# A change to a kernel

A Trainium2 kernel in raw Bass. Each change is traced through the code before it is run; then its result is given, and at the end why.

## The inputs

From the reference program:

~~~python
kernel_name = 'mk_flamingo_gated_d2_seqx_r8_5703f4'
~~~

The reference program's inputs, by name, type and shape:

~~~text
x: float32 [2, 512, 128]
ctx_768: float32 [2, 154, 96]
mask_BxS2_bk0: bool [2, 154]
g_xattn: float32 [2]
g_ffn: float32 [2]
L0_xattn_ln_x_g: float32 [96]
L0_xattn_ln_x_b: float32 [96]
L0_xattn_ln_l_g: float32 [128]
L0_xattn_ln_l_b: float32 [128]
L0_xattn_qn_g: float32 [64]
L0_xattn_kn_g: float32 [64]
L0_xattn_Wq: float32 [128, 128]
L0_xattn_Wkv: float32 [256, 96]
L0_xattn_Wlkv: float32 [256, 128]
L0_xattn_Wo: float32 [128, 128]
L0_xattn_bo: float32 [128]
L0_ffn_Wr: float32 [128, 8]
L0_ffn_Wg: float32 [8, 128, 512]
L0_ffn_Wu: float32 [8, 128, 512]
L0_ffn_Wd: float32 [8, 512, 128]
L1_xattn_wq: float32 [128, 128]
L1_xattn_bq: float32 [128]
L1_xattn_wk: float32 [96, 128]
L1_xattn_bk: float32 [128]
L1_xattn_wv: float32 [96, 128]
L1_xattn_bv: float32 [128]
L1_xattn_wo: float32 [128, 128]
L1_xattn_bo: float32 [128]
L1_ffn_Ws1: float32 [128, 512]
L1_ffn_bs1: float32 [512]
L1_ffn_Ws2: float32 [256, 128]
L1_ffn_bs2: float32 [128]
L1_ffn_We1: float32 [12, 128, 768]
L1_ffn_be1: float32 [12, 768]
L1_ffn_We2: float32 [12, 384, 128]
L1_ffn_be2: float32 [12, 128]
L1_ffn_Wr: float32 [128, 12]
L1_ffn_br: float32 [12]
~~~

## The kernel

This version passes the check below. Parts that the changes do not touch are left out, as marked.

~~~python
import math
from contextlib import ExitStack
import concourse.bass as bass
from concourse import mybir
from concourse.alu_op_type import AluOpType as ALU
ACT = mybir.ActivationFunctionType
AX = mybir.AxisListType
F32 = mybir.dt.float32
F32R = mybir.dt.float32r
U8 = mybir.dt.uint8
I32 = mybir.dt.int32
P = 128
B, S, D = 2, 512, 128
T = B * S // P
TB = S // P
N = B * S
CK, DC = 154, 96
KR = CK - P
H0, HD0 = 2, 64
H1, HD1 = 16, 8
G1 = 4
E0, E1 = 8, 12
# ... lines 23 to 29 left out
COLS = 512
class Layer:
# ... lines 32 to 36 left out
        self.all_experts = experts + (1 if shared_blocks else 0)
# ... lines 38 to 42 left out
    def last_steps(self):
        return self.steps + 2 * self.shared_blocks
def flamingo(nc, A, out):
    with ExitStack() as ctx:
        def sb(name, shape, dt=F32):
            return ctx.enter_context(nc.sbuf_tensor(name, shape, dt))
        def sem(name):
            return ctx.enter_context(nc.semaphore(name))
        xres = sb("xres", [P, T, D])
        z = sb("z", [P, T, D])
        zT = sb("zT", [P, N])
# ... lines 54 to 58 left out
        half = sb("half", [P, 32])
# ... lines 60 to 62 left out
        rstd = sb("rstd", [P, T])
# ... lines 64 to 69 left out
        rT = sb("rT", [DC, 4, P])
# ... lines 71 to 77 left out
        b1 = sb("b1", [P, 4, D])
# ... lines 79 to 87 left out
        woT = sb("woT", [P, P])
        w1 = sb("w1", [P, 2, P])
        w1c = sb("w1c", [DC, 2, P])
# ... lines 91 to 99 left out
        ckv = sb("ckv", [P, 4, 2 * P])
# ... lines 101 to 104 left out
        stage = sb("stage", [P, 6144])
        q_s = sb("q_s", [P, 4096], F32R)
        k_a = sb("k_a", [P, 5120], F32R)
        k_b = sb("k_b", [P, 1024], F32R)
        v_a = sb("v_a", [P, 4352])
        v_b = sb("v_b", [P, 1280])
# ... lines 111 to 127 left out
        yT = free[:, 2 * N:3 * N]
# ... lines 129 to 132 left out
        ps = ctx.enter_context(nc.psum_tensor("ps", [P, BANKS, COLS], F32))
        dve_link, act_link, pool_link = sem("dve_link"), sem("act_link"), sem("pool_link")
        x_in, ctx_in, w0_in, vec_in, w1_in = (sem(n) for n in ("x_in", "ctx_in", "w0_in", "vec_in", "w1_in"))
        const_ready, zeroed = sem("const_ready"), sem("zeroed")
        var_ready, rstd_ready, z_ready, zT_psum, zT_ready = (
            sem(n) for n in ("var_ready", "rstd_ready", "z_ready", "zT_psum", "zT_ready"))
        gate_ready = sem("gate_ready")
        wT_psum, wT_ready, cT_psum, cT_ready, cz_ready = (
            sem(n) for n in ("wT_psum", "wT_ready", "cT_psum", "cT_ready", "cz_ready"))
        proj_psum, proj_used, cproj_psum, cproj_used = (
            sem(n) for n in ("proj_psum", "proj_used", "cproj_psum", "cproj_used"))
        ss_ready, rn_ready = sem("ss_ready"), sem("rn_ready")
# ... lines 145 to 152 stand in the diff
        shift_staged, shift_psum, shift_ready = sem("shift_staged"), sem("shift_psum"), sem("shift_ready")
        scores_ready, probs_ready, pv_done = sem("scores_ready"), sem("probs_ready"), sem("pv_done")
        oT_ready, o_psum, res_ready = sem("oT_ready"), sem("o_psum"), sem("res_ready")
        route_psum, gap_ready, e_ready, comb_staged, comb_psum, comb_ready = (
            sem(n) for n in ("route_psum", "gap_ready", "e_ready", "comb_staged", "comb_psum", "comb_ready"))
        y_turned, y_added, out_done = sem("y_turned"), sem("y_added"), sem("out_done")
        ffn_sem = [{n: sem(f"{n}_{i}") for n in (
            "w_in_a", "w_in_b", "w_high", "up_split", "w_split", "g_ready", "u_ready", "act_ready", "hid_ready", "hh_ready",
            "hl_ready", "down_done", "y_used", "y_summed", "c_ready", "c_copied")} for i in range(2)]
        HEAD_START = {"hid_ready": 1, "hl_ready": 2, "down_done": 2, "y_used": 2, "c_copied": 2}
        LAYERS = [Layer(E0, 4, ACT.Silu, 0), Layer(E1, 3, ACT.Gelu, 2)]
# ... lines 164 to 167 left out
            def do(ins, wait=True):
                count[0] += 1
                ins.then_inc(link, 1)
                if wait:
                    eng.wait_ge(link, count[0])
# ... lines 173 to 178 left out
        k_b0 = k_b[:, :].rearrange("p (s b h k) -> p s b h k", s=2, b=B, h=H0)
        v_a0 = v_a[:, 0:2560].rearrange("p (t h c) -> p t h c", h=H0, c=P)
        v_b0 = v_b[:, 0:512].rearrange("p (b h c) -> p b h c", b=B, h=H0)
        st_q1 = stage[:, 0:4096].rearrange("p (t h c) -> p t h c", t=T, h=H1)
        st_k1 = stage[:, 4096:6144].rearrange("p (m h c) -> p m h c", m=4, h=H1)
        q_s1 = q_s[:, :].rearrange("p (g n) -> p g n", g=G1)
        k_a1 = k_a[:, 0:4096].rearrange("p (b g j k) -> p b g j k", b=B, g=G1, j=4)
        k_b1 = k_b[:, :].rearrange("p (b g k) -> p b g k", b=B, g=G1)
# ... lines 187 to 193 stand in the diff
        @block.sync
        def _(sp):
            x_rows = A["x"].rearrange("b (t p) d -> p (b t) d", p=P)
            sp.dma_start(xres[:, :, :], x_rows).then_inc(x_in, 16)
            sp.dma_start(ctx_rows[:, 0:2, :], A["ctx_768"][:, 0:P, :].rearrange("b p c -> p b c")).then_inc(ctx_in, 16)
            sp.dma_start(ctx_rows[0:KR, 2:4, :],
                         A["ctx_768"][:, P:CK, :].rearrange("b p c -> p b c")).then_inc(ctx_in, 16)
            for dst, src in (
# ... lines 202 to 205 left out
                sp.dma_start(dst, src).then_inc(w0_in, 16)
            for dst, src in (
# ... lines 208 to 217 left out
                sp.dma_start(dst, src).then_inc(vec_in, 16)
            sp.wait_ge(const_ready, 1)
            for b in range(B):
                sp.dma_start(mcol8[:, b:b + 1], A["mask_BxS2_bk0"][b, 0:P].unsqueeze(1)).then_inc(vec_in, 16)
# ... lines 222 to 224 left out
            def expert_loads(layer, e, b):
                into = ffn_sem[layer][("w_in_a", "w_in_b")[b]]
                w = LAYERS[layer].blocks * P
                if layer == 0:
                    srcs = [A["L0_ffn_Wg"][e, :, :].rearrange("a p n -> p (a n)"),
                            A["L0_ffn_Wu"][e, :, :].rearrange("a p n -> p (a n)")]
                    sp.dma_start(raw[:, b, 0:w], srcs[0]).then_inc(into, 16)
                    sp.dma_start(raw[:, b, w:2 * w], srcs[1]).then_inc(into, 16)
                    down = A["L0_ffn_Wd"][e, :, :]
                else:
                    sp.dma_start(raw[:, b, 0:2 * w], A["L1_ffn_We1"][e, :, :].rearrange("a p n -> p (a n)")).then_inc(into, 32)
# ... lines 236 to 252 stand in the diff
                    (w1c[:, 0, :], A["L1_xattn_wk"]), (w1c[:, 1, :], A["L1_xattn_wv"]),
                    (b1[:, 0, :], A["L1_xattn_bq"].partition_broadcast(P)),
                    (b1[:, 1, :], A["L1_xattn_bk"].partition_broadcast(P)),
                    (b1[:, 2, :], A["L1_xattn_bv"].partition_broadcast(P)),
                    (b1[:, 3, :], A["L1_xattn_bo"].partition_broadcast(P)),
# ... lines 258 to 260 left out
                    (beR[72:76, :], A["L1_ffn_bs1"].rearrange("(c n) -> c n", n=P)),
                    (be2[0:E1, :], A["L1_ffn_be2"]), (be2[LO:LO + E1, :], A["L1_ffn_be2"]),
# ... lines 263 to 269 stand in the diff
                         A["L1_ffn_Ws2"].rearrange("(c p) n -> p c n", p=P)).then_inc(ffn_sem[1]["w_in_a"], 16)
            for m in range(2):
                sp.wait_ge(y_added, 2 + m + 1)
                sp.dma_start(out.rearrange("b (t p) d -> p (b t) d", p=P)[:, 4 * m:4 * m + 4, :],
                             xres[:, 4 * m:4 * m + 4, :]).then_inc(out_done, 16)
            sp.wait_ge(out_done, 32)
        N_W0, N_VEC, N_W1 = 4 * 16, (11 + 6) * 16, 16 * 16
        def turned_to0(i):
            if i < 4:
                part, packed = divmod(i, 2)
# ... lines 280 to 283 left out
            part, h = divmod(r - 2, 2)
            return k_a0[:, part, b, h, P:5 * P].rearrange("p (a k) -> p a k", a=4)
        def turned_from0(i, a):
            if i < 4:
                part, packed = divmod(i, 2)
# ... lines 289 to 293 left out
            part, h = divmod(r - 2, 2)
# ... lines 295 to 299 left out
        def row_scores1(pe, t):
            b = t // TB
            pe.wait_ge(q1_turned, t + 1)
# ... lines 303 to 317 left out
        def _(pool):
# ... lines 319 to 322 left out
            pool.memset(half[:, :], -0.5).then_inc(const_ready, 1)
# ... lines 324 to 326 left out
            pool.memset(comb_st[:, :, :], 0.0).then_inc(zeroed, 1)
            pool.memset(cT[:, 2:4, :], 0.0).then_inc(zeroed, 1)
            pool.memset(rT[:, 2:4, :], 0.0).then_inc(zeroed, 1)
            for q in ffn_sem:
                for name, count in HEAD_START.items():
                    pool.sem_inc(q[name], count)
            def power(count, dst, exponents, x=None):
                pool.wait_ge(var_ready, count)
                pool.tensor_tensor(dst, dst if x is None else x, exponents, ALU.pow).then_inc(rstd_ready, 1)
# ... lines 336 to 338 left out
            for x in (hh, hl):
                pool.memset(x[:, :, :].bitcast(F32), 0.0).then_inc(zeroed, 1)
            pool.memset(v_a[:, 0:2560], 1.0).then_inc(zeroed, 1)
            pool.memset(v_b[:, :], 0.0).then_inc(zeroed, 1)
# ... lines 343 to 358 left out
            for j in range(4):
                rows = pad1[32 * j:32 * j + 32, :]
                do(pool.affine_select(out=rows, in_=rows, compare_op=ALU.is_ge, fill=-BIG, base=KR - 1,
# ... lines 362 to 367 stand in the diff
                    w = 2 * blocks * P
                    pool.wait_ge(q[("w_in_a", "w_in_b")[b]], 48 * (k + 1))
                    pool.tensor_tensor(wh[:, b, 0:w], raw[:, b, 0:w], zero[:, 0:1].broadcast_to([P, w]), ALU.add)\
                        .then_inc(q["w_high"], 1)
                    if layer == 1:
                        cols = slice(6 * e, 6 * e + 2 * blocks) if isinstance(e, int) else bass.ds(6 * e, 6)
# ... lines 374 to 377 left out
                def split_down(e, b, blocks):
                    cols = slice(2 * blocks * P, 3 * blocks * P)
                    pool.tensor_tensor(wh[:, b, cols], raw[:, b, cols], zero[:, 0:1].broadcast_to([P, blocks * P]),
                                       ALU.add).then_inc(q["w_high"], 1)
# ... lines 382 to 384 left out
                    pool.tensor_tensor(wl[:, b, cols], raw[:, b, cols], wh[:, b, cols].bitcast(F32),
                                       ALU.subtract).then_inc(q["w_split"], 1)
                def add_y(m, n):
                    pool.wait_ge(q["y_used"], m + 3)
                    pool.wait_ge(q["y_summed"], m + 1)
                    part = yT[:, n * COLS:(n + 1) * COLS]
                    pool.tensor_tensor(part, part, ytmp[:, n, :], ALU.add).then_inc(q["y_summed"], 1)
                if layer == 1:
                    pool.wait_ge(beT_ready, 1)
                    pool.wait_ge(ffn_sem[0]["down_done"], LAYERS[0].pairs * LAYERS[0].steps + 2)
# ... lines 395 to 421 left out
            def gap_exponential(count):
                pool.wait_ge(gap_ready, count)
# ... lines 424 to 445 stand in the diff
            def copy(dst, src):
                return act.activation(dst, src, ACT.Copy)
            def gate(layer, k, s, last):
                L, q = LAYERS[layer], ffn_sem[layer]
# ... lines 450 to 462 left out
            def ffn(layer):
                L, q = LAYERS[layer], ffn_sem[layer]
                def high(k, s, last):
                    u, j, blocks = L.place(s, last)
                    g = L.steps * k + s
                    act.wait_ge(q["hid_ready"], g + 2)
                    act.wait_ge(q["down_done"], g + 1)
                    copy(hh[:, s % 2, :], ps[:, 2 + s % 4, :]).then_inc(q["hh_ready"], 1)
                    if j == 0:
                        m, n = 4 * k + u, u % 2
                        act.wait_ge(q["c_ready"], m + 1)
                        act.wait_ge(q["y_used"], m + 1)
                        copy(cbs[:, n, :], ps[:, 6 + n, :]).then_inc(q["c_copied"], 1)
                with act.Fori(0, L.pairs - 1) as k:
                    for s in range(L.steps):
                        high(k, s, False)
                        gate(layer, k, s + 2, False)
                k = L.pairs - 1
                for s in range(L.last_steps()):
                    high(k, s, True)
                    if s + 2 < L.last_steps():
                        gate(layer, k, s + 2, True)
            def exponentials(units, base, bias_of, between):
                for u in range(units):
# ... lines 487 to 489 left out
                    if u >= 4:
                        act.wait_ge(pv_done, base + u - 3)
                    act.activation(probs[:, u % 4, :], ps[:, u % 4, :], ACT.Exp, bias=bias_of(u))\
                        .then_inc(probs_ready, 1)
            def turned_tokens(index, m, bank, parts):
                act.wait_ge(zT_psum, 2 * index + m + 1)
                cols = slice(m * COLS, (m + 1) * COLS)
                copy(zT[:, cols], ps[:, bank, :]).then_inc(zT_ready, 1)
                if parts:
                    copy(zh[:, cols], ps[:, bank, :]).then_inc(zh_ready, 1)
            def combine_columns(count):
                for m in range(2):
                    act.wait_ge(comb_psum, count + m + 1)
                    copy(combT[:, m * COLS:(m + 1) * COLS], ps[:, OWN[m], :]).then_inc(comb_ready, 1)
# ... lines 504 to 508 left out
            copy(woT[:, :], ps[:, 3, 2 * P:3 * P]).then_inc(wT_ready, 1)
            act.wait_ge(cT_psum, 1)
            act.wait_ge(zeroed, 3)
# ... lines 512 to 523 left out
            for m in range(2):
                act.wait_ge(zT_psum, m + 1)
                act.activation(zT[:, m * COLS:(m + 1) * COLS], ps[:, m, :], ACT.Identity,
                               scale=colv[:, 0:1], bias=colv[:, 1:2]).then_inc(zT_ready, 1)
# ... lines 528 to 531 left out
            for t in range(T):
                act.wait_ge(proj_psum, t + 1)
                copy(qkv[:, t, :], ps[:, t % 4, 0:3 * P]).then_inc(proj_used, 1)
            act.wait_ge(zeroed, 7)
# ... lines 536 to 541 left out
            for b in range(B):
                copy(v_a0[:, 5 * b, :, 0:HD0], ckv[:, b, P:2 * P].rearrange("p (h c) -> p h c", h=H0))
                for h in range(H0):
                    rows = slice(64 * h, 64 * h + 64)
                    last = copy(v_b0[rows, b, h, 0:HD0], ckv[rows, 2 + b, P + HD0 * h:P + HD0 * h + HD0])
            last.then_inc(kv_ready, 1)
            for i in range(16):
                if i in BY_DVE:
                    continue
                act.wait_ge(turn_psum, i + 1)
                copy(turned_to0(i), turned_bank0(i)).then_inc(turned_a, 1)
            for m in range(2):
                act.wait_ge(shift_psum, m + 1)
                copy(combT[:, m * COLS:(m + 1) * COLS], ps[:, m, :]).then_inc(shift_ready, 1)
            def bias0(u):
                b, r = divmod(u, 11)
                if r == 0:
                    return mcol[:, 2 + b:3 + b]
# ... lines 560 to 570 stand in the diff
                copy(q_s1[:, :, t * P:(t + 1) * P], ps[:, 6 if done is q1_turned else 7, :]
                     .rearrange("p (g k) -> p g k", g=G1)).then_inc(done, 1)
            for t in range(T + 1):
                if t < T:
                    act.wait_ge(q1_turn_psum, t + 1)
                    queries(q1_turned, t)
# ... lines 577 to 586 left out
            for m in range(2):
                act.wait_ge(yinit_psum, m + 1)
                copy(yT[:, m * COLS:(m + 1) * COLS], ps[:, OWN[m], :]).then_inc(y_init, 1)
            ffn(1)
        @block.tensor
        def _(pe):
            def turn(dst, src, rows=P):
                return pe.transpose(dst, src, ident[0:rows, 0:rows])
            def up(layer, k, s, last):
                L, q = LAYERS[layer], ffn_sem[layer]
# ... lines 597 to 604 left out
                cols = slice(n * COLS, (n + 1) * COLS)
                for bank, at, done in ((s % 2, layer, "g_ready"), (2 + s % 4, 1 - layer, "u_ready")):
                    w = slice((at * blocks + j) * P, (at * blocks + j + 1) * P)
                    pe.matmul(ps[:, bank, :], wl[:, b, w], zh[:, cols], start=True, stop=False)
# ... lines 609 to 614 stand in the diff
            def ffn(layer):
                L, q = LAYERS[layer], ffn_sem[layer]
                def spread(m, e, b, n):
                    if n == 0:
                        pe.wait_ge(q["w_split"], e + 1)
                    pe.wait_ge(q["y_used"], m + 1)
                    pe.matmul(ps[:, 6 + n, :], selp[:, b, :], combT[:, n * COLS:(n + 1) * COLS],
                              start=True, stop=True).then_inc(q["c_ready"], 1)
                def down(k, s, last):
                    u, j, blocks = L.place(s, last)
                    g = L.steps * k + s
                    m, b, n = 4 * k + u, (u // 2) % 2, u % 2
                    if j == 0:
                        pe.wait_ge(q["c_copied"], m + 3)
                    pe.wait_ge(q["hh_ready"], g + 1)
                    pe.wait_ge(q["hl_ready"], g + 3)
                    w = slice((2 * blocks + j) * P, (2 * blocks + j + 1) * P)
                    bank = ps[:, 6 + n, :]
                    pe.matmul(bank, wl[:, b, w], hh[:, s % 2, :], start=(j == 0), stop=False)
                    pe.matmul(bank, wh[:, b, w], hl[:, s % 2, :], start=False, stop=False)
                    pe.matmul(bank, wh[:, b, w], hh[:, s % 2, :], start=False, stop=(j == blocks - 1))\
                        .then_inc(q["down_done"], 1)
                    if j == blocks - 1 and not (last and s + 1 == L.last_steps()):
                        spread(m + 1, 2 * k + (u + 1) // 2, ((u + 1) // 2) % 2, (u + 1) % 2)
                spread(0, 0, 0, 0)
                with pe.Fori(0, L.pairs - 1) as k:
                    for s in range(L.steps):
                        up(layer, k, s + LEAD, False)
                        down(k, s, False)
                k = L.pairs - 1
# ... lines 645 to 651 stand in the diff
                    last = turn(ps[:, bank, t % TB * P:(t % TB + 1) * P], z[:, t, :])
                last.then_inc(zT_psum, 1)
            def attend(units, base, scores, values, between):
# ... lines 655 to 660 left out
                for u in range(units):
# ... lines 662 to 666 left out
                    values(u, probs[:, u % 4, :]).then_inc(pv_done, 1)
            def project_out(layer, m, w):
                pe.wait_ge(oT_ready, 4 * layer + 2 * m + 2)
                for t in range(TB * m, TB * m + TB):
                    last = pe.matmul(ps[:, OWN[m], t % TB * P:(t % TB + 1) * P], oT[:, t * P:(t + 1) * P], w,
                                     start=True, stop=True)
                last.then_inc(o_psum, 1)
            def turn_attended(layer, m):
                pe.wait_ge(res_ready, 2 * layer + m + 1)
                turn_tokens(2 * layer + 1, m, OWN[m])
            def route(layer, m, w, experts):
                pe.wait_ge(zT_ready, 4 * layer + 2 + m + 1)
# ... lines 679 to 682 left out
            def turn_combine(layer):
                pe.wait_ge(comb_staged, layer + 1)
                for t in range(T):
                    last = turn(ps[:, OWN[t // TB], t % TB * P:(t % TB + 1) * P], comb_st[:, t, :])
                    if t % TB == TB - 1:
                        last.then_inc(comb_psum, 1)
            def wait_parts(layer, m):
                pe.wait_ge(zh_ready, 2 * layer + m + 1)
                pe.wait_ge(zl_ready, 2 * layer + m + 1)
# ... lines 692 to 704 stand in the diff
            turn(ps[:, 2, P:2 * P], wlkv[:, 0, :])
            turn(ps[:, 2, 2 * P:3 * P], wlkv[:, 1, :])
            turn(ps[0:DC, 3, 0:P], wkv[:, 0, :])
            turn(ps[0:DC, 3, P:2 * P], wkv[:, 1, :])
            turn(ps[:, 3, 2 * P:3 * P], wo0[:, :]).then_inc(wT_psum, 1)
            pe.wait_ge(ctx_in, 32)
            pe.wait_ge(cz_ready, 4)
            for bank, src in ((4, ctx_z), (5, ctx_rows)):
# ... lines 713 to 724 left out
            pe.wait_ge(zT_ready, 2)
# ... lines 726 to 732 left out
            for i in range(16):
# ... lines 734 to 738 left out
                last.then_inc(turn_psum, 1)
# ... lines 740 to 778 left out
                                     skip_group_check=True)
                return last
# ... lines 781 to 820 stand in the diff
                                st_q1[:, t, 4 * g:4 * g + 4, :].rearrange("p h c -> p (h c)"))
                last.then_inc(done, 1)
# ... lines 823 to 827 left out
            for t in range(T):
                pe.wait_ge(q1_staged, t // 4 + 1)
                if t >= 1:
                    pe.wait_ge(q1_turned, t)
                turn_queries(t, 6, q1_turn_psum)
                if t >= 1:
                    row_scores1(pe, t - 1)
                if t >= 2:
                    full_queries(t - 2)
            row_scores1(pe, T - 1)
            full_queries(T - 2)
            full_queries(T - 1)
            def scores1(u, bank):
                b, r = divmod(u, 20)
                g, j = divmod(r, 5)
                k = k_b1[:, b, g, :] if j == 4 else k_a1[:, b, g, j, :]
                return pe.matmul(bank, k, q_s1[:, g, b * COLS:(b + 1) * COLS], start=True, stop=True)
            def values1(u, p):
# ... lines 846 to 850 left out
                else:
                    v = v_a1[:, b, a, (4 * c + j) * P:(4 * c + j + 1) * P]
# ... lines 853 to 858 stand in the diff
            wait_parts(1, 0)
            first_ups(1)
            project_out(1, 1, w1[:, 1, :])
            turn_attended(1, 1)
            route(1, 1, wr1[:, :], E1)
            turn_combine(1)
            before_experts(1)
            for m in range(2):
                pe.matmul(ps[:, OWN[m], :], be2[:, :], combT[:, m * COLS:(m + 1) * COLS].bitcast(F32),
# ... lines 868 to 874 stand in the diff
            def statistics(x, st, out_mv, parts):
                for i, (rows, m) in enumerate(parts):
                    do(dve.bn_stats(st[0:rows, m, :], x[0:rows, m, :]), i == len(parts) - 1)
                for i, (rows, m) in enumerate(parts):
                    do(dve.bn_aggr(out_mv[0:rows, m, :], st[0:rows, m, :]), i == len(parts) - 1)
            def variance(tiles, twice=False):
                statistics(xres, stats, mv, [(P, t) for t in tiles])
                part = slice(tiles[0], tiles[-1] + 1)
                var = mv[:, part, 1:2].rearrange("p t o -> p (t o)")
                a, c = (1 + LN_EPS, LN_EPS * LN_EPS) if twice else (1.0, LN_EPS)
                dve.tensor_scalar(rstd[:, part], var, a, c, ALU.mult, ALU.add).then_inc(var_ready, 1)
            def scale_tokens(tiles, count):
                dve.wait_ge(rstd_ready, count)
                for t in tiles:
                    dve.tensor_scalar(z[:, t, :], xres[:, t, :], mv[:, t, 0:1], rstd[:, t:t + 1],
                                      ALU.subtract, ALU.mult).then_inc(z_ready, 1)
            def add_bias(index, bias):
                dve.wait_ge(gate_ready, 1)
                dve.wait_ge(z_ready, T * (index + 1))
                do(dve.scalar_tensor_tensor(out=xres[:, :, :], in0=bias.unsqueeze(1).broadcast_to([P, T, D]),
                                            scalar=tg[:, index // 2:index // 2 + 1], in1=xres[:, :, :],
                                            op0=ALU.mult, op1=ALU.add))
            def divide_by_sums(layer, b, i):
                dve.wait_ge(pv_done, (11 * b + (6, 11)[i], 22 + 20 * b + 10 * (i + 1))[layer])
                bank = ps[:, 4 + 2 * b + i, :]
# ... lines 900 to 905 left out
            def add_attention(layer, m):
                dve.wait_ge(o_psum, 2 * layer + m + 1)
                part = xres[:, 4 * m:4 * m + 4, :].rearrange("p t d -> p (t d)")
                dve.scalar_tensor_tensor(out=part, in0=ps[:, OWN[m], :], scalar=tg[:, layer:layer + 1],
                                         in1=part, op0=ALU.mult, op1=ALU.add).then_inc(res_ready, 1)
# ... lines 911 to 916 left out
            def logits(layer, m, experts):
                dve.wait_ge(route_psum, 2 * layer + m + 1)
                tiles = slice(TB * m, TB * m + TB)
                src = ps[:, OWN[m] - 1, 0:T * 16].rearrange("p (t e) -> p t e", t=T)[:, tiles, 0:experts]
                dst = small[:, 0, 0:T * experts].rearrange("p (t e) -> p t e", t=T)[:, tiles, :]
                if layer == 0:
# ... lines 923 to 928 stand in the diff
                u, j, blocks = L.place(s, last)
                g = L.steps * k + s
                dve.wait_ge(q["act_ready"], g + 1)
                dve.wait_ge(q["u_ready"], g + 1)
                if layer == 0:
                    ins = dve.tensor_tensor(bank, bank, act_out[:, s % 2, :], ALU.mult)
# ... lines 935 to 939 left out
            def attended(layer, experts, count):
                for i in range(2):
                    divide_by_sums(layer, 0, i)
                add_attention(layer, 0)
                variance(range(0, TB))
                scale_tokens(range(0, TB), count)
                logits(layer, 0, experts)
                low_tokens(layer, 0)
                for i in range(2):
                    divide_by_sums(layer, 1, i)
                multiply(layer, 0, 0, False)
                add_attention(layer, 1)
                variance(range(TB, T))
                multiply(layer, 0, 1, False)
                scale_tokens(range(TB, T), count + 1)
                low_tokens(layer, 1)
                logits(layer, 1, experts)
            def choose(layer, experts):
# ... lines 958 to 992 left out
            def ffn(layer):
                L, q = LAYERS[layer], ffn_sem[layer]
                def low(k, s):
                    g = L.steps * k + s
                    dve.wait_ge(q["hid_ready"], g + 2)
                    dve.wait_ge(q["hh_ready"], g + 1)
                    dve.wait_ge(q["down_done"], g + 1)
                    dve.tensor_tensor(hl[:, s % 2, :], ps[:, 2 + s % 4, :], hh[:, s % 2, :].bitcast(F32),
                                      ALU.subtract).then_inc(q["hl_ready"], 1)
                def weigh(k, u, end):
                    m, n = 4 * k + u, u % 2
                    dve.wait_ge(q["down_done"], L.steps * k + end + 2)
                    dve.wait_ge(q["c_copied"], m + 3)
                    dve.wait_ge(q["y_summed"], m + 1)
                    dve.tensor_tensor(ytmp[:, n, :], ps[:, 6 + n, :], cbs[:, n, :], ALU.mult).then_inc(q["y_used"], 1)
                low(0, 0)
                with dve.Fori(0, L.pairs - 1) as k:
                    for s in range(1, L.steps + 1):
                        multiply(layer, k, s + 1, False)
                        low(k, s)
                        if s % L.blocks == 0:
                            weigh(k, s // L.blocks - 1, s)
                k, total = L.pairs - 1, L.last_steps()
                for s in range(1, total + 1):
                    if s + 1 < total:
# ... lines 1018 to 1032 stand in the diff
            do(dve.tensor_scalar(crstd[:, 0:2], cmv[:, 0:2, 1:2].rearrange("p a o -> p (a o)"), LN_EPS, None, ALU.add))
            dve.tensor_scalar(crstd[0:KR, 2:4], cmv[0:KR, 2:4, 1:2].rearrange("p a o -> p (a o)"), LN_EPS, None,
                              ALU.add).then_inc(var_ready, 1)
            dve.wait_ge(rstd_ready, 1)
            for m in range(4):
                rows = slice(0, P if m < 2 else KR)
                dve.tensor_scalar(ctx_z[rows, m, :], ctx_rows[rows, m, :], cmv[rows, m, 0:1], crstd[rows, m:m + 1],
# ... lines 1040 to 1057 left out
            for m in range(2):
                tiles = slice(TB * m, TB * m + TB)
                dve.wait_ge(proj_used, TB * m + TB)
# ... lines 1061 to 1066 left out
            dve.wait_ge(zeroed, 5)
            for rows, blocks, heads in ((slice(0, P), slice(0, 2), slice(0, 2)),
                                        (slice(0, 64), slice(2, 4), slice(0, 1)), (slice(64, P), slice(2, 4), slice(1, 2))):
                src = ckeys[rows, blocks, heads, :]
# ... lines 1071 to 1096 left out
            dve.wait_ge(zeroed, 7)
            for h in range(H0):
                last = dve.memset(v_b0[64 * h:64 * h + 64, :, h, 64:P], 1.0)
            last.then_inc(kv_ready, 1)
            for i in BY_DVE:
                dve.wait_ge(turn_psum, i + 1)
# ... lines 1103 to 1106 left out
                row = ps[:, 2 * (u % 4):2 * (u % 4) + 2, :].rearrange("p a n -> p (a n)")[:, 0:COLS + CK]
                dve.tensor_reduce(mx[:, t, h:h + 1], row, AX.X, ALU.max).then_inc(mx_used, 1)
            dve.wait_ge(mx_used, 2 * T)
# ... lines 1110 to 1129 stand in the diff
                src = ckv[rows, blocks, 0:P].rearrange("p m (h d) -> p m h d", h=H1)[:, :, heads, :]
                dst = st_k1[rows, blocks, heads, :]
                do(dve.tensor_copy(dst[:, :, :, 0:8].bitcast(F32R), src))
                dve.tensor_copy(dst[:, :, :, 8:16].bitcast(F32R), src)
# ... lines 1134 to 1150 stand in the diff
                do(dve.scalar_tensor_tensor(out=dst, in0=ps[:, 2 + m, :].rearrange("p (t c) -> p t c", t=4),
                                            scalar=HD1 ** -0.5, in1=b1[:, 0, :].unsqueeze(1).broadcast_to([P, 4, P]),
                                            op0=ALU.mult, op1=ALU.add))
                src = dst.rearrange("p t (h d) -> p t h d", h=H1)
                st = st_q1[:, 4 * m:4 * m + 4, :, :]
                do(dve.tensor_copy(st[:, :, :, 0:8].bitcast(F32R), src))
# ... lines 1157 to 1172 stand in the diff
                    if g < G1:
                        dve.tensor_reduce(mx[:, t, 4 * g:4 * g + 4], ps[:, g, :].rearrange("p (j k) -> p j k", j=4),
                                          AX.X, ALU.max).then_inc(mx1_used, 1)
                    else:
                        dve.tensor_reduce(mx[:, t, H1:2 * H1], ps[:, 4 + t % 2, :].rearrange("p (h k) -> p h k", h=H1)
                                          [:, :, 0:KR], AX.X, ALU.max).then_inc(mx1_used, 1)
                dve.wait_ge(mx1_used, 5 * t + 5)
# ... lines 1180 to 1189 stand in the diff
        "L1_xattn_wq", "L1_xattn_bq", "L1_xattn_wk", "L1_xattn_bk", "L1_xattn_wv", "L1_xattn_bv", "L1_xattn_wo",
        "L1_xattn_bo", "L1_ffn_Ws1", "L1_ffn_bs1", "L1_ffn_Ws2", "L1_ffn_bs2", "L1_ffn_We1", "L1_ffn_be1",
# ... lines 1192 to 1206 left out
~~~

## The check

Each version is built for the chip and then run in the instruction-level simulator with its race detector on. The run must end, and the outputs must be finite and agree with the reference within bounds. A version can fail by a data race, a semaphore race, a deadlock, NaN or inf, wrong values, a read of memory that it has not written, or a refusal by the build. The simulator fills memory that was never written with NaN and refuses most reads of bytes that still belong to an earlier tile.

## Change 1, to the kernel above

~~~diff
--- before.py
+++ after.py
@@ -145,8 +145,8 @@
         staged, turn_psum, turned_a, turned_v = (sem(n) for n in ("staged", "turn_psum", "turned_a", "turned_v"))
         kv_ready = sem("kv_ready")
         mx_psum, mx_used, zh_ready, zl_ready = (sem(n) for n in ("mx_psum", "mx_used", "zh_ready", "zl_ready"))
-        q1_psum, kv1_psum, k1_staged, k1_psum, k1_ready, q1_staged, q1_turned = (
-            sem(n) for n in ("q1_psum", "kv1_psum", "k1_staged", "k1_psum", "k1_ready", "q1_staged", "q1_turned"))
+        q1_psum, kv1_psum, k1_staged, k1_psum, k1_ready, v1_ready, q1_staged, q1_turned = (
+            sem(n) for n in ("q1_psum", "kv1_psum", "k1_staged", "k1_psum", "k1_ready", "v1_ready", "q1_staged", "q1_turned"))
         q1_turn_psum, q1_full_psum, q1_full, mx1_psum, mx1_used, shift1_staged = (
             sem(n) for n in ("q1_turn_psum", "q1_full_psum", "q1_full", "mx1_psum", "mx1_used", "shift1_staged"))
         beT_psum, beT_ready, yinit_psum, y_init = (sem(n) for n in ("beT_psum", "beT_ready", "yinit_psum", "y_init"))
@@ -187,7 +187,7 @@
         v_a1 = v_a[:, :].rearrange("p (b a c) -> p b a c", b=B, a=2)
         v_b1 = v_b[:, :].rearrange("p (b a c) -> p b a c", b=B, a=2)
         OWN = (5, 7)
-        PROJECT0, TURN0, ROUTE0 = 14, 17, 19
+        KEYS1, PROJECT0, TURN0, ROUTE0 = 3, 14, 17, 19
         PROJECT1, TURN1, ROUTE1 = 26, 33, 37
         LEAD = 3
         block = ctx.enter_context(nc.Block())
@@ -236,17 +236,16 @@
                     down = A["L1_ffn_We2"][e, :, :]
                 sp.dma_start(raw[:, b, 2 * w:3 * w].rearrange("p (c n) -> p c n", n=P),
                              down.rearrange("a (c p) n -> p (a c) n", p=P)).then_inc(into, 16)
-            def layer_loads(layer):
-                L, q = LAYERS[layer], ffn_sem[layer]
-                if layer == 1:
-                    sp.wait_ge(ffn_sem[0]["w_split"], E0)
+            def first_loads(layer):
                 for b in range(2):
                     expert_loads(layer, slice(b, b + 1), b)
+            def later_loads(layer):
+                L, q = LAYERS[layer], ffn_sem[layer]
                 with sp.Fori(1, L.pairs) as k:
                     for b in range(2):
                         sp.wait_ge(q["w_split"], 2 * k + b - 1)
                         expert_loads(layer, bass.ds(2 * k + b, 1), b)
-            layer_loads(0)
+            first_loads(0)
             sp.wait_ge(const_ready, 7)
             for dst, src in (
                     (w1[:, 0, :], A["L1_xattn_wq"]), (w1[:, 1, :], A["L1_xattn_wo"]),
@@ -263,7 +262,10 @@
                     (be2[E1:E1 + 1, :], A["L1_ffn_bs2"].unsqueeze(0)),
                     (be2[LO + E1:LO + E1 + 1, :], A["L1_ffn_bs2"].unsqueeze(0))):
                 sp.dma_start(dst, src).then_inc(w1_in, 16)
-            layer_loads(1)
+            later_loads(0)
+            sp.wait_ge(ffn_sem[0]["w_split"], E0)
+            first_loads(1)
+            later_loads(1)
             sp.wait_ge(ffn_sem[1]["w_split"], E1 - 1)
             sp.dma_start(raw[:, 0, 0:4 * P], A["L1_ffn_Ws1"]).then_inc(ffn_sem[1]["w_in_a"], 32)
             sp.dma_start(raw[:, 0, 4 * P:6 * P].rearrange("p (c n) -> p c n", n=P),
@@ -362,6 +364,9 @@
                                       pattern=[[0, 1]], channel_multiplier=-1))
             pool.memset(beR[:, :], 0.0).then_inc(const_ready, 1)
             pool.memset(be2[:, :], 0.0).then_inc(const_ready, 1)
+            pool.wait_ge(turn_psum, 16)
+            pool.memset(stage[:, 4096:6144], 0.0).then_inc(zeroed, 1)
+            pool.memset(stage[:, 0:4096], 0.0).then_inc(zeroed, 1)
             def ffn(layer, between):
                 L, q = LAYERS[layer], ffn_sem[layer]
                 def split_up(e, k, b, blocks):
@@ -424,22 +429,29 @@
                 pool.tensor_tensor(small[:, 15, 0:T], euler[:, :], small[:, 15, 0:T], ALU.pow).then_inc(e_ready, 1)
             def before_layer0():
                 power(6, rstd[:, 0:TB], half[:, 0:TB])
+                pool.wait_ge(pv_done, 22)
+                pool.memset(k_a[:, 0:4096].bitcast(F32), 0.0).then_inc(zeroed, 1)
                 power(7, rstd[:, TB:T], half[:, 0:TB])
                 gap_exponential(1)
                 do(pool.memset(yT[:, :], 0.0))
                 pool.sem_inc(ffn_sem[0]["y_summed"], 2)
-                pool.memset(stage[:, :], 0.0).then_inc(zeroed, 1)
-                pool.memset(v_a[:, :], 0.0).then_inc(zeroed, 1)
-                pool.memset(v_b[:, :], 0.0).then_inc(zeroed, 1)
-                pool.memset(k_a[:, :].bitcast(F32), 0.0).then_inc(zeroed, 1)
+                do(pool.memset(v_b[:, :], 0.0))
+                do(pool.memset(v_a[:, :], 0.0))
+                for j in range(4):
+                    do(pool.memset(v_b[32 * j:32 * j + 32, :].rearrange("p (b g s) -> p b g s", b=B, g=G1)
+                                   [:, :, :, 64 + 8 * j:72 + 8 * j], 1.0))
+                for b in range(B):
+                    last = pool.memset(v_a1[:, b, :, :].rearrange("p a (r s) -> p a r s", s=136)[:, :, :, 64:72], 1.0)
+                last.then_inc(zeroed, 1)
             def before_layer1():
-                power(9, rstd[:, 0:TB], half[:, 0:TB])
-                power(10, rstd[:, TB:T], half[:, 0:TB])
+                power(10, rstd[:, 0:TB], half[:, 0:TB])
+                power(11, rstd[:, TB:T], half[:, 0:TB])
                 gap_exponential(2)
                 pool.wait_ge(y_init, 2)
                 pool.sem_inc(ffn_sem[1]["y_summed"], 2)
             ffn(0, before_layer0)
-            power(8, rstd[:, :], half[:, 0:T])
+            power(8, rstd[:, 0:TB], half[:, 0:TB])
+            power(9, rstd[:, TB:T], half[:, 0:TB])
             ffn(1, before_layer1)
         @block.scalar
         def _(act):
@@ -560,11 +572,32 @@
                 return mcol[:, b:b + 1] if r % 5 == 1 else 0.0
             exponentials(22, 0, bias0, {TURN0 + 2: lambda: turned_tokens(1, 0, OWN[0], True)})
             first_gates(0)
+            act.wait_ge(zeroed, 10)
+            for i in range(4):
+                act.wait_ge(k1_psum, i + 1)
+                bank = ps[:, 5 + i % 2, :].rearrange("p (g k) -> p g k", g=G1)
+                if i >= 2:
+                    copy(k_b1[:, i - 2, :, :], bank).then_inc(k1_ready, 1)
+                    continue
+                for j in range(4):
+                    rows = slice(32 * j, 32 * j + 32)
+                    last = copy(k_a1[rows, i, :, j, :], bank[rows, :, :])
+                last.then_inc(k1_ready, 1)
             turned_tokens(1, 1, OWN[1], True)
             combine_columns(0)
             ffn(0)
             act.wait_ge(beT_psum, 1)
             copy(beT[:, :], ps[:, 7, 0:76]).then_inc(beT_ready, 1)
+            act.wait_ge(zeroed, 11)
+            for b in range(B):
+                copy(v_a1[:, b, :, :].rearrange("p a (r s) -> p a r s", s=136)[:, :, :, 0:8],
+                     ckv[:, b, P:2 * P].rearrange("p (a r d) -> p a r d", a=2, r=8))
+            vb = v_b[:, :].rearrange("p (b g s) -> p b g s", b=B, g=G1)
+            for j in range(4):
+                rows = slice(32 * j, 32 * j + 32)
+                last = copy(vb[rows, :, :, 8 * j:8 * j + 8],
+                            ckv[rows, 2:4, P:2 * P].rearrange("p b (g j d) -> p b g j d", g=G1, j=4)[:, :, :, j, :])
+            last.then_inc(v1_ready, 1)
             for m in range(2):
                 turned_tokens(2, m, m, False)
             def queries(done, t):
@@ -609,6 +642,12 @@
                     pe.matmul(ps[:, bank, :], wh[:, b, w], zl[:, cols], start=False, stop=False)
                     pe.matmul(ps[:, bank, :], wh[:, b, w], zh[:, cols], start=False, stop=True)\
                         .then_inc(q[done], 1)
+            def turn_result(layer, m):
+                q, units = ffn_sem[layer], 2 * LAYERS[layer].all_experts
+                pe.wait_ge(q["y_summed"], units + m + 1)
+                for t in range(TB):
+                    last = turn(ps[:, m, t * P:(t + 1) * P], yT[:, (TB * m + t) * P:(TB * m + t + 1) * P])
+                last.then_inc(y_turned, 1)
             def first_ups(layer):
                 for s in range(LEAD):
                     up(layer, 0, s, False)
@@ -645,7 +684,10 @@
                 for s in range(L.last_steps()):
                     if s + LEAD < L.last_steps():
                         up(layer, k, s + LEAD, True)
+                    if s + 1 == L.last_steps():
+                        turn_result(layer, 0)
                     down(k, s, True)
+                turn_result(layer, 1)
             def turn_tokens(index, m, bank):
                 for t in range(TB * m, TB * m + TB):
                     pe.wait_ge(z_ready, T * index + t + 1)
@@ -692,13 +734,20 @@
             def before_experts(layer):
                 wait_parts(layer, 1)
                 pe.wait_ge(comb_ready, 2 * layer + 2)
-            def turn_result(layer):
-                q, units = ffn_sem[layer], 2 * LAYERS[layer].all_experts
-                pe.wait_ge(q["y_summed"], units + 2)
-                for t in range(T):
-                    last = turn(ps[:, t // 4, t % 4 * P:(t % 4 + 1) * P], yT[:, t * P:(t + 1) * P])
-                    if t % 4 == 3:
-                        last.then_inc(y_turned, 1)
+            def keys1():
+                pe.wait_ge(w1_in, N_W1)
+                for m in range(4):
+                    last = pe.matmul(ps[:, 6 + m // 2, m % 2 * 256:m % 2 * 256 + 256], rT[:, m, :],
+                                     w1c[:, :, :].rearrange("p a c -> p (a c)"), start=True, stop=True)
+                last.then_inc(kv1_psum, 1)
+            def turn_keys1(i):
+                pe.wait_ge(k1_staged, 1)
+                if i >= 2:
+                    pe.wait_ge(k1_ready, i - 1)
+                for g in range(G1):
+                    last = turn(ps[:, 5 + i % 2, g * P:(g + 1) * P],
+                                st_k1[:, i, 4 * g:4 * g + 4, :].rearrange("p h c -> p (h c)"))
+                last.then_inc(k1_psum, 1)
             pe.wait_ge(const_ready, 3)
             pe.wait_ge(w0_in, N_W0)
             turn(ps[:, 2, 0:P], wq0[:, :])
@@ -781,40 +830,30 @@
             pe.wait_ge(shift_ready, 2)
             pe.wait_ge(kv_ready, 2)
             attend(22, 0, scores0, values0,
-                   {PROJECT0: lambda: project_out(0, 0, woT[:, :]), TURN0: lambda: turn_attended(0, 0),
+                   {KEYS1: keys1, 11: lambda: pe.wait_ge(k1_staged, 1),
+                    PROJECT0: lambda: project_out(0, 0, woT[:, :]), TURN0: lambda: turn_attended(0, 0),
                     ROUTE0: lambda: route(0, 0, wr0[:, :], E0)})
             wait_parts(0, 0)
             first_ups(0)
+            turn_keys1(0)
             project_out(0, 1, woT[:, :])
+            for i in range(1, 4):
+                turn_keys1(i)
             turn_attended(0, 1)
+            pe.wait_ge(k1_ready, 4)
             route(0, 1, wr0[:, :], E0)
             turn_combine(0)
             before_experts(0)
             ffn(0)
-            turn_result(0)
-            pe.wait_ge(w1_in, N_W1)
             turn(ps[:, 7, 0:P], beR[:, :]).then_inc(beT_psum, 1)
-            for m in range(4):
-                last = pe.matmul(ps[:, 4 + m // 2, m % 2 * 256:m % 2 * 256 + 256], rT[:, m, :],
-                                 w1c[:, :, :].rearrange("p a c -> p (a c)"), start=True, stop=True)
-            last.then_inc(kv1_psum, 1)
-            pe.wait_ge(k1_staged, 1)
-            for i in range(4):
-                if i == 1:
-                    pe.wait_ge(beT_ready, 1)
-                for g in range(G1):
-                    last = turn(ps[:, (6, 7, 4, 5)[i], g * P:(g + 1) * P],
-                                st_k1[:, i, 4 * g:4 * g + 4, :].rearrange("p h c -> p (h c)"))
-                last.then_inc(k1_psum, 1)
             for m in range(2):
                 turn_tokens(2, m, m)
-            pe.wait_ge(zT_ready, 6)
-            for t in range(T):
-                last = pe.matmul(ps[:, 2 + t // 4, t % 4 * P:(t % 4 + 1) * P], zT[:, t * P:(t + 1) * P],
-                                 w1[:, 0, :], start=True, stop=True)
-                if t % 4 == 3:
-                    last.then_inc(q1_psum, 1)
-            pe.wait_ge(k1_ready, 4)
+                pe.wait_ge(zT_ready, 4 + m + 1)
+                for t in range(TB * m, TB * m + TB):
+                    last = pe.matmul(ps[:, 2 + m, t % TB * P:(t % TB + 1) * P], zT[:, t * P:(t + 1) * P],
+                                     w1[:, 0, :], start=True, stop=True)
+                last.then_inc(q1_psum, 1)
+            pe.wait_ge(beT_ready, 1)
             def turn_queries(t, bank, done):
                 for g in range(G1):
                     last = turn(ps[:, bank, g * P:(g + 1) * P],
@@ -853,6 +892,7 @@
                 return pe.matmul(ps[:, 4 + 2 * b + a, :], v, p, start=(c == 0 and j == 0), stop=(c == 1 and j == 4))
             pe.wait_ge(q1_full, T)
             pe.wait_ge(mx1_used, 5 * T)
+            pe.wait_ge(v1_ready, 1)
             attend(40, 22, scores1, values1,
                    {PROJECT1: lambda: project_out(1, 0, w1[:, 1, :]), TURN1: lambda: turn_attended(1, 0),
                     ROUTE1: lambda: route(1, 0, wr1[:, :], E1)})
@@ -868,7 +908,6 @@
                           start=True, stop=True).then_inc(yinit_psum, 1)
             pe.wait_ge(y_init, 2)
             ffn(1)
-            turn_result(1)
         @block.vector
         def _(dve):
             do = linked(dve, dve_link)
@@ -923,6 +962,11 @@
                     do(dve.tensor_copy(dst, src))
                 else:
                     do(dve.tensor_tensor(dst, src, br[:, :].unsqueeze(1).broadcast_to([P, TB, experts]), ALU.add))
+            def add_result(layer, m):
+                dve.wait_ge(y_turned, 2 * layer + m + 1)
+                part = xres[:, 4 * m:4 * m + 4, :].rearrange("p t d -> p (t d)")
+                dve.tensor_tensor(part, part, ps[:, m, :], ALU.add).then_inc(y_added, 1)
+                dve.wait_ge(y_added, 2 * layer + m + 1)
             def multiply(layer, k, s, last):
                 bank = ps[:, 2 + s % 4, :]
                 L, q = LAYERS[layer], ffn_sem[layer]
@@ -1018,15 +1062,11 @@
                         multiply(layer, k, s + 1, True)
                     if s < total:
                         low(k, s)
+                    else:
+                        add_result(layer, 0)
                     u, j, blocks = L.place(s - 1, True)
                     if j == blocks - 1:
                         weigh(k, u, s)
-            def add_result(layer):
-                for m in range(2):
-                    dve.wait_ge(y_turned, 2 * layer + m + 1)
-                    part = xres[:, 4 * m:4 * m + 4, :].rearrange("p t d -> p (t d)")
-                    dve.tensor_tensor(part, part, ps[:, m, :], ALU.add).then_inc(y_added, 1)
-                dve.wait_ge(y_added, 2 * layer + 2)
             do(dve.memset(crstd[:, :], 1.0))
             dve.wait_ge(ctx_in, 32)
             statistics(ctx_rows, cstats, cmv, [(P, 0), (P, 1), (KR, 2), (KR, 3)])
@@ -1110,20 +1150,14 @@
             dve.wait_ge(zeroed, 1)
             dve.tensor_scalar(comb_st[:, :, 0:2].bitcast(F32R), mx[:, :, 0:H0],
                               -1.0, None, ALU.mult).then_inc(shift_staged, 1)
-            attended(0, E0, 6)
-            choose(0, E0)
-            ffn(0)
-            add_result(0)
-            variance(range(T))
-            scale_tokens(range(T), 8)
             dve.wait_ge(w1_in, N_W1)
-            add_bias(2, b1[:, 3, :])
+            dve.wait_ge(kv_ready, 2)
             for m in range(2):
                 dve.wait_ge(kv1_psum, 1)
-                do(dve.tensor_tensor(ckv[:, 2 * m:2 * m + 2, :], ps[:, 4 + m, :].rearrange("p (b c) -> p b c", b=B),
+                do(dve.tensor_tensor(ckv[:, 2 * m:2 * m + 2, :], ps[:, 6 + m, :].rearrange("p (b c) -> p b c", b=B),
                                      b1[:, 1:3, :].rearrange("p a c -> p (a c)").unsqueeze(1).broadcast_to([P, B, 2 * P]),
                                      ALU.add))
-            dve.wait_ge(zeroed, 11)
+            dve.wait_ge(zeroed, 8)
             for rows, blocks, j in [(slice(0, P), slice(0, 2), None)] + \
                     [(slice(32 * j, 32 * j + 32), slice(2, 4), j) for j in range(4)]:
                 heads = slice(0, H1) if j is None else slice(j, H1, 4)
@@ -1134,17 +1168,16 @@
                 dve.tensor_tensor(dst[:, :, :, 16:24].bitcast(F32R), src, dst[:, :, :, 0:8], ALU.subtract)
                 last = dve.memset(dst[:, :, :, 24:25], 1.0)
             last.then_inc(k1_staged, 1)
-            for b in range(B):
-                va = v_a1[:, b, :, :].rearrange("p a (r s) -> p a r s", s=136)
-                do(dve.tensor_copy(va[:, :, :, 0:8], ckv[:, b, P:2 * P].rearrange("p (a r d) -> p a r d", a=2, r=8)), False)
-                do(dve.memset(va[:, :, :, 64:72], 1.0), False)
-            vb = v_b[:, :].rearrange("p (b g s) -> p b g s", b=B, g=G1)
-            for j in range(4):
-                rows = slice(32 * j, 32 * j + 32)
-                src = ckv[rows, 2:4, P:2 * P].rearrange("p b (g j d) -> p b g j d", g=G1, j=4)[:, :, :, j, :]
-                do(dve.tensor_copy(vb[rows, :, :, 8 * j:8 * j + 8], src), False)
-                do(dve.memset(vb[rows, :, :, 64 + 8 * j:72 + 8 * j], 1.0), j == 3)
             do(dve.tensor_scalar(b1[:, 0, :], b1[:, 0, :], HD1 ** -0.5, None, ALU.mult))
+            attended(0, E0, 6)
+            choose(0, E0)
+            ffn(0)
+            variance(range(0, TB))
+            add_result(0, 1)
+            scale_tokens(range(0, TB), 8)
+            variance(range(TB, T))
+            scale_tokens(range(TB, T), 9)
+            dve.wait_ge(zeroed, 9)
             for m in range(2):
                 dve.wait_ge(q1_psum, m + 1)
                 dst = qkv[:, 4 * m:4 * m + 4, 0:P]
@@ -1157,16 +1190,6 @@
                 dve.tensor_copy(st[:, :, :, 16:24].bitcast(F32R), src)
                 dve.tensor_tensor(st[:, :, :, 8:16].bitcast(F32R), src, st[:, :, :, 0:8], ALU.subtract)\
                     .then_inc(q1_staged, 1)
-            for i in range(4):
-                dve.wait_ge(k1_psum, i + 1)
-                bank = ps[:, (6, 7, 4, 5)[i], :].rearrange("p (g k) -> p g k", g=G1)
-                if i >= 2:
-                    dve.tensor_copy(k_b1[:, i - 2, :, :], bank).then_inc(k1_ready, 1)
-                    continue
-                for j in range(4):
-                    rows = slice(32 * j, 32 * j + 32)
-                    last = dve.tensor_copy(k_a1[rows, i, :, j, :], bank[rows, :, :])
-                last.then_inc(k1_ready, 1)
             for t in range(T):
                 for g in range(G1 + 1):
                     dve.wait_ge(mx1_psum, 5 * t + g + 1)
@@ -1180,10 +1203,11 @@
                 do(dve.tensor_tensor(small[:, t % 2, 0:H1], mx[:, t, 0:H1], mx[:, t, H1:2 * H1], ALU.max))
                 dve.tensor_scalar(st_q1[:, t, :, 24:25].rearrange("p h o -> p (h o)").bitcast(F32R),
                                   small[:, t % 2, 0:H1], -1.0, None, ALU.mult).then_inc(shift1_staged, 1)
-            attended(1, E1, 9)
+            add_bias(2, b1[:, 3, :])
+            attended(1, E1, 10)
             choose(1, E1)
             ffn(1)
-            add_result(1)
+            add_result(1, 1)
 _INS = ["x", "ctx_768", "mask_BxS2_bk0", "g_xattn", "g_ffn", "L0_xattn_ln_x_g", "L0_xattn_ln_x_b",
         "L0_xattn_ln_l_g", "L0_xattn_ln_l_b", "L0_xattn_qn_g", "L0_xattn_kn_g", "L0_xattn_Wq", "L0_xattn_Wkv",
         "L0_xattn_Wlkv", "L0_xattn_Wo", "L0_xattn_bo", "L0_ffn_Wr", "L0_ffn_Wg", "L0_ffn_Wu", "L0_ffn_Wd",
~~~

### Trace

1. The diff, hunk by hunk.
 - Semaphores: `v1_ready` is added, and `KEYS1 = 3`.
 - SP: `layer_loads` is split, and the `w1_in` loads move ahead of `later_loads(0)`.
 - Pool: the `stage` memsets move early behind `turn_psum` 16. The `k_a` memset moves between powers 6 and 7 behind `pv_done` 22. Pool takes over the ones in `v_a` and `v_b`. The powers become 8, 9, 10, 11.
 - ACT: takes over the copies into `k_a1`/`k_b1` (`k1_ready`) and the V copies (`v1_ready`).
 - PE: `turn_result(layer, m)` is split, with half 0 before the last `down`. `keys1` uses banks 6, 7, and `turn_keys1` uses banks 5, 6. Layer 1 query projection goes per half into banks 2, 3. `pe.wait_ge(k1_ready, 4)` after it is removed, and `beT_ready` is waited there.
 - DVE: `add_result(layer, m)` is split. The key staging moves before `attended(0)`, and the DVE key copies are removed. `add_bias(2)` moves after the row maxima.

2. SP and `zeroed`. `w1_in` still has 16 loads behind `const_ready` 7. Pool makes both increments that complete it before its new `turn_psum` wait, so SP is not held by that wait. `zeroed` counts: 3 (`comb_st`, `cT`, `rT`), 5 (`hh`, `hl`), 7 (`v_a`, `v_b`), 8 and 9 (the parts of `stage`), 10 (`k_a`), 11 (V). DVE waits 8 for `st_k1` and 9 for `st_q1`; ACT waits 10 for `k_a1` and 11 for V. All match.

3. Are the old readers finished when Pool clears? `stage` is cleared after `turn_psum` 16, the last of the 16 layer 0 turns. `k_a`, `v_b` and `v_a` follow `pv_done` 22, the last layer 0 value product, and its scores come earlier on PE. The V views: 1280/8 = 160 columns per group, ones at 64+8j up to 96; 4352/4 = 1088 = 8·136. ACT writes columns 0:8 and 8j:8j+8, after 11. These are disjoint from the ones. Closed.

4. `keys1` in banks 6, 7. Batch 0 of layer 0 has units 0 to 10 and accumulates in banks 4, 5; batch 1 starts at unit 11 in 6, 7. The earlier row maxima used all eight banks, but DVE waits `mx_used` 2T before `shift_staged`, which leads to `shift_ready` 2. DVE reads banks 6, 7 into `ckv` and later increments `k1_staged`; the entry at 11 waits for it. The body of `attend` is partly left out, so the exact place of the entry is not printed. DVE needs only `w1_in`, `kv_ready` 2, `kv1_psum` and `zeroed` 8, none of which needs unit 11, so no cycle. Layer 0 readers of `ckv` end before `kv_ready` 2.

5. `turn_keys1`. i=0 writes bank 5 after `wait_parts(0, 0)`, when ACT's `zh` copy and DVE's low part are done. i=1 writes bank 6 after `project_out(0, 1)` has waited `oT_ready` 4, hence after batch 1 was divided. i=2 waits `k1_ready` 1 (bank 5), i=3 waits 2 (bank 6). `route(0, 1)` in bank 6 and the combine turn in 5 follow `k1_ready` 4. ACT reaches the copies after `first_gates(0)`; Pool reaches `zeroed` 10 through power 6 and `pv_done` 22, and neither needs the later ACT copies. No cycle.

6. `turn_result(0, 0)`. Layer 0 has U = 16 units. `y_summed` starts at 2, and after unit 14, the last with n=0, it is 17 = U+1, the awaited value. Unit 14 ends at step 11 and is weighed at s=12, before `down(15)`. Bank 0 was last used by the gate of step 14; `down(14)` waited `hh_ready` 63 (g = 48 + 14), which follows multiply 14 and hence `act_ready` 63. DVE runs `low(15)` at s=15, then `add_result(0, 0)` at s=16, then `weigh`. Bank 1 is turned after `y_summed` 18. Layer 1: U = 26, 16 last steps, unit 24 ends at step 13 and is weighed at s=14. The order holds again, and output halves still wait 3 and 4.

7. Powers and bias. `var_ready` 8 and 9 come from the two halves, 10 and 11 from `attended(1, E1, 10)`. `add_bias(2)` waits `z_ready` 24 and stands before layer 1 attention. Bank 0 is rewritten by `turn_tokens(2, 0, 0)` only after `z_ready` 17, behind both `add_result` halves. Closed.

8. Removed waits around the layer 1 queries. PE writes `ps[:, 2 + m, ...]`, so half 1 lies in bank 3, and DVE reads it in `in0=ps[:, 2 + m, :]`. Who keeps PE from overwriting bank 3 before that read?
 - Before the change, DVE ran both m passes, then the four key copies incrementing `k1_ready`. PE waited `k1_ready` 4 before the query loop. That wait followed both bank reads.
 - After it, ACT makes all four increments during layer 0, and `wait_ge(k1_ready, 4)` stands before `route(0, 1)`. At the query loop PE waits only `beT_ready` 1, an ACT copy from bank 7 that does not depend on the DVE query reads.

9. The loop by hand. t=0: `q1_staged` ≥ 1 (half 0), turn queries into bank 6. t=1: `q1_staged` ≥ 1 again, since 1//4+1 = 1; `q1_turned` ≥ 1; turn queries; then `row_scores1(pe, 0)`. DVE's reader shows the banks of these scores: `ps[:, g, :]` for g = 0..3 and `4 + t % 2`. So g=3 for tile 0 overwrites bank 3. The second `q1_staged`, which alone follows DVE's read of half 1, is first demanded at t=4.
   Does another wait cover it? `q1_turned` 1 is ACT's copy of tile 0, dependent on half 0 only. `mx1_used` comes from DVE after both m passes, but the first scores of t=0 have no earlier maximum to wait for; the first `mx1_used` increment depends on those scores. Lines 303 to 317 inside `row_scores1` are left out; the printed head waits only `q1_turned, t + 1`. DVE program order (half 1 after half 0) says nothing to PE.
   The PE write and DVE read of bank 3 are therefore unordered. The Trainium skill's PSUM page says bank access must be guarded by semaphore, and that a matmul against a VectorE read of the same bank and quadrant is a collision error.

10. Remaining places. `v1_ready` precedes layer 1 attention, and ACT sends it after its V copies, with `ckv` complete by the earlier `k1_psum`. `beT_ready` precedes bank 7 use by full queries. Both close.

11. Ranking. The one fault found is the lost ordering on bank 3: the old `k1_ready` wait also carried the end of DVE's query reads. In time the DVE read may well come first, so the values could be right, but nothing printed orders it. The race detector should report PE's tile 0, g=3 score write against DVE's half 1 read. The reservation is the left-out body of `row_scores1`.

Verdict before the run: it fails with a data race (chance of passing: 17 in 100).

### Result

The version failed with a data race.

~~~text
PsumBankConflict: PSUM bank conflict (core 0): PE WRITE(ps) and the earlier DVE READ(ps) both use PSUM bank 3, partitions 0-31, and nothing orders them: the earlier instruction is DVE instruction #368 and engine PE is only synchronized with DVE instructions through #367.
Prior Instruction I-4037 : DVE TensorScalarPtr wait:S[q1_psum]>=2 out=[dt.float32@qkv_set+1536:[[3072, 128], [384, 4], [1, 128]]] in=[dt.float32@ps_set+1536:[[4096, 128], [1, 512]], 0.3535533905932738, dt.float32@b1_set:[[512, 128], [0, 4], [1, 128]]] op0=AluOpType.mult reverse0=False op1=AluOpType.add reverse1=False apply_transpose=False is_tensor_scalar_addr=False is_scalar_tensor_tensor=True is_tensor_tensor_scan=False negate_second_output=False  update:S[dve_link]++1
Current Instruction I-2493 :  PE Matmult out=[dt.float32@ps_set+1536:[[4096, 128], [1, 512]]] in=[dt.float32r@k_a_set+1536:[[5120, 128], [1, 512]], dt.float32r@q_s_set+3072:[[4096, 128], [1, 128]]] start_tensor_calc=True stop_tensor_calc=True tile_size=(128, 128) tile_position=(0, 0)  update:S[mx1_psum]++1
~~~

## Trying a fix

Steps 8 and 9 found it. DVE instruction #368 (I-4037, `q1_psum` ≥ 2) is the half 1 read; PE's I-2493 is the tile 0, g=3 score in bank 3. PE must wait for `q1_staged` 2 before its first scores; t=0 needs only half 0.

~~~diff
--- before.py
+++ after.py
@@ -866,5 +866,5 @@
                 turn_queries(t, 7, q1_full_psum)
             for t in range(T):
-                pe.wait_ge(q1_staged, t // 4 + 1)
+                pe.wait_ge(q1_staged, min(t, 1) + 1)
                 if t >= 1:
                     pe.wait_ge(q1_turned, t)
~~~

At t=1 PE now waits `q1_staged` 2, which DVE gives after its bank 3 read, and only then calls `row_scores1(pe, 0)`. DVE's half 1 needs `q1_psum` 2 and `zeroed` 9, neither of which depends on the scores, so no cycle arises. The count never exceeds the two increments. The remaining risk is a fault in layer 1 that this one hid, such as in the split `turn_result` or the left-out lines. Chance of passing: 86 in 100.

The patched version passed the check.

The run confirms that `q1_staged` 2 at t = 1 orders the half 1 read before the tile 0 scores, and that no second fault stops the check; the patched version was not run on a chip. The patch cures the fault. It gives up one overlap: `turn_queries(1, 6, q1_turn_psum)` needs only half 0 but now waits for half 1. The same wait directly before the first `row_scores1` would keep it.

## Why change 1 failed

The rule comes from the message and the Trainium skill's PSUM page: two engines that use one bank and quadrant must be ordered. In the passing kernel DVE made the `k1_ready` increments after both query reads, and PE waited for all four before the query loop, so that wait also protected bank 3.

On a chip, overlap raises `PSUM_COLLISION` and can corrupt the read. An early score would also overwrite the projection. Whether timing brings them together is not run.

The trace in hindsight. Steps 8 and 9 decided it and hold. The recount agrees that the failing version first demands `q1_staged` 2 at t = 4, and that `y_summed` reaches 17 after unit 14. Step 9 carried a reservation about the left-out body of `row_scores1`; the message settles it, since no wait there covers the read. Step 11's remark that the read may well come first agrees with the message, which calls it the earlier DVE READ; for a chip it is a guess, not run. Steps 2 and 4 also lean on unprinted parts, the `const_ready` increments and the body of `attend`. The patched version passed with those parts unchanged, which supports their closing in the simulator only.

To carry over. When a semaphore's increments move to another engine or an earlier point, list every earlier read and write the old increments also ordered by program order, and check each PSUM bank and each buffer reused after the old wait for another wait that orders it.
